# A change to a kernel

A Trainium2 kernel in Tile for eight cores. Each change is traced through the code before it is run; then its result is given, and at the end why.

## The inputs

From the reference program:

~~~python
kernel_name = 'mk_prb_d1_jaxref_r4_7eaeff'
~~~

The reference program's inputs, by name, type and shape, before any split over the cores:

~~~text
L0_attn_x: bfloat16 [2, 2048, 256]
L0_attn_means: bfloat16 [8, 256]
L0_attn_prompt_weight: bfloat16 [16, 256]
L0_attn_x_proj_weight: bfloat16 [64, 256]
L0_attn_dt_projs_weight: bfloat16 [256, 32]
L0_attn_dt_projs_bias: bfloat16 [256]
L0_attn_A_logs: bfloat16 [256, 16]
L0_attn_Ds: bfloat16 [256]
L0_ffn_w_gate: bfloat16 [256, 8]
L0_ffn_w1: bfloat16 [8, 256, 512]
L0_ffn_w3: bfloat16 [8, 256, 512]
L0_ffn_w2: bfloat16 [8, 512, 256]
~~~

## The kernel

This version passes the check below.

~~~python
from concourse import mybir
import concourse.bass as bass
from concourse.libnrt import PhysicalAddress, get_dma_mask_from_physical, logical_to_physical_core_id
from concourse.masks import make_identity, make_upper_triangular
F32 = mybir.dt.float32
BF = mybir.dt.bfloat16
I16 = mybir.dt.int16
I32 = mybir.dt.int32
A = mybir.ActivationFunctionType
ALU = mybir.AluOpType
AX = mybir.AxisListType
ET = mybir.EngineType
GROUPS = [list(range(8))]
N_CHUNK = 4
CH = 512
DA_BUFS = 12
PM_BUFS = 4
def input_shard_spec():
    q = ("core_b", "hbm")
    return {
        "L0_attn_x": ("core_a", q, None),
        "L0_attn_dt_projs_weight": (q, None),
        "L0_attn_dt_projs_bias": (q,),
        "L0_attn_A_logs": (q, None),
        "L0_attn_Ds": (q,),
    }
def kernel(tc, ins, outs):
    nc = tc.nc
    v, s, g, pe, sy = nc.vector, nc.scalar, nc.gpsimd, nc.tensor, nc.sync
    x_d = ins["L0_attn_x"]
    out = outs[0]
    pid = nc.partition_id()
    b4 = (pid // 4) * 4
    q4 = (pid % 4) * 4
    yd = nc.dram_tensor("y_all", [2048, 8, 64], BF)
    scr = nc.dram_tensor("scratch", [2, 64], BF)
    bcd = nc.dram_tensor("bc_rows", [N_CHUNK, 32, CH], BF)
    pd = nc.dram_tensor("p_rows", [8, 512], BF)
    with (
        tc.tile_pool(name="const", bufs=1) as cp,
        tc.tile_pool(name="head", bufs=1) as hp,
        tc.tile_pool(name="wts", bufs=3) as wp,
        tc.tile_pool(name="big", bufs=2) as bp,
        tc.tile_pool(name="work", bufs=3) as kp,
        tc.tile_pool(name="ps", bufs=1, space=bass.MemoryType.PSUM) as ps,
        tc.tile_pool(name="ph", bufs=4, space=bass.MemoryType.PSUM) as ph,
        tc.tile_pool(name="pa", bufs=1, space=bass.MemoryType.PSUM) as pa,
    ):
        every = cp.tile([128, 4, 8, 256], BF, name="every")
        rec_o = hp.tile([128, 8, 4, 8], BF, name="rec_o")
        rec_u = bp.tile([128, 8, 4, 64], BF, name="rec_u", tag="pm", bufs=PM_BUFS)
        rec_d = bp.tile([128, 8, 4, 64], BF, name="rec_d", tag="pm", bufs=PM_BUFS)
        with tc.collective(replica_groups=GROUPS,
                           shared_outs=[rec_o[:], rec_u[:], rec_d[:], yd.ap()[:, :, :], every[:]],
                           sems=11) as cc, tc.manual_schedule():
            body(tc, nc, ins, out, cc, pid, b4, q4, yd, bcd, pd, scr, cp, hp, wp, bp, kp, ps, ph, pa,
                 every, rec_o, rec_u, rec_d)
def body(tc, nc, ins, out, cc, pid, b4, q4, yd, bcd, pd, scr, cp, hp, wp, bp, kp, ps, ph, pa,
         every, rec_o, rec_u, rec_d):
    v, s, g, pe, sy = nc.vector, nc.scalar, nc.gpsimd, nc.tensor, nc.sync
    x_d = ins["L0_attn_x"]
    wsm = hp.tile([128, 256], BF, name="wsm")
    x_sb = cp.tile([128, 4, 256], BF, name="x_sb")
    wg = hp.tile([128, 2, 8], BF, name="wg")
    dtw = hp.tile([64, 128], BF, name="dtw")
    alog = hp.tile([128, 8], BF, name="alog")
    dtb16 = hp.tile([128, 1], BF, name="dtb16")
    ds16 = hp.tile([64, 1], BF, name="ds16")
    v.memset(dtw[:], 0.0)
    xv = x_d[0].rearrange("(j p) d -> p j d", p=128)
    sy.dma_start(out=x_sb[:, 0:2], in_=xv[:, 0:2])
    s.dma_start(out=wsm[0:64, :], in_=ins["L0_attn_x_proj_weight"][:, :])
    sy.dma_start(out=x_sb[:, 2:4], in_=xv[:, 2:4])
    s.dma_start(out=wsm[64:72, :], in_=ins["L0_attn_means"][:, :])
    s.dma_start(out=wsm[72:88, :], in_=ins["L0_attn_prompt_weight"][:, :])
    s.preload_act_table_set("natural_log_exp_and_others")
    sy.dma_start(out=wg[:], in_=ins["L0_ffn_w_gate"].rearrange("(k p) e -> p k e", p=128))
    wts = {}
    def load_w(e):
        w1 = wp.tile([128, 2, 512], BF, name="w1", tag="w1")
        w3 = wp.tile([128, 2, 512], BF, name="w3", tag="w3")
        w2 = wp.tile([128, 4, 256], BF, name="w2", tag="w2")
        sy.dma_start(out=w1[:], in_=ins["L0_ffn_w1"][e].rearrange("(k p) h -> p k h", p=128))
        sy.dma_start(out=w3[:], in_=ins["L0_ffn_w3"][e].rearrange("(k p) h -> p k h", p=128))
        sy.dma_start(out=w2[:], in_=ins["L0_ffn_w2"][e].rearrange("(k p) d -> p k d", p=128))
        wts[e] = (w1, w3, w2)
    sy.dma_start(out=dtw[:, 64:96], in_=ins["L0_attn_dt_projs_weight"][:, :])
    load_w(0)
    for h in range(2):
        sy.dma_start(out=alog[64 * h : 64 * h + 64, :], in_=ins["L0_attn_A_logs"][:, 8 * h : 8 * h + 8])
        sy.dma_start(out=dtb16[64 * h : 64 * h + 64, :], in_=ins["L0_attn_dt_projs_bias"][:].unsqueeze(1))
    sy.dma_start(out=ds16[:], in_=ins["L0_attn_Ds"][:].unsqueeze(1))
    ident = cp.tile([128, 128], BF, name="ident")
    make_identity(nc, ident[:])
    ones = hp.tile([128, 128], BF, name="ones")
    v.memset(ones[:], 1.0)
    eps = hp.tile([128, 1], F32, name="eps")
    v.memset(eps[:], 1e-5)
    ones_f = hp.tile([128, 128], F32, name="ones_f")
    v.memset(ones_f[:], 1.0)
    dmat = cp.tile([128, 64], BF, name="dmat")
    v.memset(dmat[:], 0.0)
    desc = hp.tile([128, 8], F32, name="desc")
    g.iota(out=desc[:], pattern=[[-1, 8]], base=8, channel_multiplier=0, allow_small_or_imprecise_dtypes=True)
    ranks = hp.tile([128, 8], F32, name="ranks")
    g.iota(out=ranks[:], pattern=[[1, 8]], base=0, channel_multiplier=0, allow_small_or_imprecise_dtypes=True)
    upper = hp.tile([128, 128], BF, name="upper")
    make_upper_triangular(nc, upper[:], val=1.0, diag=False)
    iota = cp.tile([128, 2048], I16, name="iota")
    g.iota(out=iota[:], pattern=[[1, 2048]], base=0, channel_multiplier=0)
    s2 = cp.tile([128, 64], BF, name="s2")
    g.tensor_tensor(out=s2[:], in0=ident[:, 0:64], in1=ident[:, 64:128], op=ALU.add)
    lu = cp.tile([128, 2, 64], BF, name="lu")
    for h in range(2):
        g.tensor_copy(out=lu[:, h], in_=ident[:, 0:64])
    wall = cp.tile([128, 2, 96], BF, name="wall")
    tps = []
    for k in range(2):
        tp = ph.tile([128, 128], BF, name="tp", tag="h")
        pe.transpose(tp[:, 0:88], wsm[0:88, 128 * k : 128 * k + 128], ident[0:88, 0:88])
        tps.append(tp)
    xT = hp.tile([128, 2, 512], BF, name="xT")
    txs = [ph.tile([128, 512], BF, name="tx", tag="h") for k in range(2)]
    for j in range(4):
        for k in range(2):
            pe.transpose(txs[k][:, 128 * j : 128 * j + 128], x_sb[:, j, 128 * k : 128 * k + 128], ident[:])
    for k in range(2):
        v.tensor_copy(out=wall[:, k, 0:88], in_=tps[k][:, 0:88])
    v.tensor_copy(out=wall[:, :, 88:96], in_=wg[:])
    for k in range(2):
        s.copy(out=xT[:, k], in_=txs[k][:])
    st = hp.tile([128, 4, 6], F32, name="st")
    mv = hp.tile([128, 4, 2], F32, name="mv")
    for j in range(2):
        v.bn_stats(out=st[:, j], in_=x_sb[:, j])
    msq = hp.tile([128, 2, 8], F32, name="msq")
    v.tensor_tensor(out=msq[:], in0=wall[:, :, 64:72], in1=wall[:, :, 64:72], op=ALU.mult)
    for j in range(2, 4):
        v.bn_stats(out=st[:, j], in_=x_sb[:, j])
    sums = ph.tile([128, 128], F32, name="sums", tag="h")
    for k in range(2):
        pe.matmul(sums[:, 0:96], ones[:], wall[:, k], start=(k == 0), stop=(k == 1))
    nrm = ph.tile([128, 128], F32, name="nrm", tag="h")
    for k in range(2):
        pe.matmul(nrm[:, 0:8], ones_f[:], msq[:, k], start=(k == 0), stop=(k == 1))
    gp = ps.tile([128, 4, 96], F32, name="gp", tag="pp")
    for j in range(4):
        for k in range(2):
            pe.matmul(gp[:, j], xT[:, k, 128 * j : 128 * j + 128], wall[:, k], start=(k == 0), stop=(k == 1))
    invn = hp.tile([128, 8], F32, name="invn")
    v.tensor_scalar(out=invn[:], in0=nrm[:, 0:8], scalar1=1e-24, scalar2=None, op0=ALU.max)
    s.activation(out=invn[:], in_=invn[:], func=A.Ln)
    s.activation(out=invn[:], in_=invn[:], func=A.Exp, scale=-0.5)
    for j in range(4):
        v.bn_aggr(out=mv[:, j], in_=st[:, j])
    sums_sb = hp.tile([128, 96], F32, name="sums_sb")
    v.tensor_copy(out=sums_sb[:], in_=sums[:, 0:96])
    nmean = hp.tile([128, 4], F32, name="nmean")
    v.tensor_scalar(out=nmean[:], in0=mv[:, :, 0], scalar1=-1.0, scalar2=None, op0=ALU.mult)
    rstd = hp.tile([128, 4], F32, name="rstd")
    s.activation(out=rstd[:], in_=mv[:, :, 1], func=A.Ln, bias=eps[:])
    s.activation(out=rstd[:], in_=rstd[:], func=A.Exp, scale=-0.5)
    sinv = hp.tile([128, 8], F32, name="sinv")
    v.tensor_tensor(out=sinv[:], in0=sums_sb[:, 64:72], in1=invn[:], op=ALU.mult)
    B48 = [128, 4, 8]
    def bc8(ap):
        return ap.unsqueeze(2).broadcast_to(B48)
    def bc4(ap):
        return ap.unsqueeze(1).broadcast_to(B48)
    sc0 = hp.tile(B48, F32, name="sc0")
    v.tensor_tensor(out=sc0[:], in0=bc8(nmean[:]), in1=bc4(sinv[:]), op=ALU.mult)
    def first_argmax(val, onehot, name):
        mx = hp.tile([128, 4], F32, name=name + "_mx")
        v.tensor_reduce(out=mx[:], in_=val, axis=AX.X, op=ALU.max)
        eq = hp.tile(B48, F32, name=name + "_eq")
        v.tensor_tensor(out=eq[:], in0=val, in1=bc8(mx[:]), op=ALU.is_ge)
        v.tensor_tensor(out=eq[:], in0=eq[:], in1=bc4(desc[:]), op=ALU.mult)
        m2 = hp.tile([128, 4], F32, name=name + "_m2")
        v.tensor_reduce(out=m2[:], in_=eq[:], axis=AX.X, op=ALU.max)
        v.tensor_tensor(out=onehot, in0=eq[:], in1=bc8(m2[:]), op=ALU.is_equal)
        return mx
    sc = hp.tile(B48, F32, name="sc")
    v.tensor_tensor(out=sc[:], in0=gp[:, :, 64:72], in1=bc4(invn[:]), op=ALU.mult)
    v.tensor_tensor(out=sc[:], in0=sc[:], in1=sc0[:], op=ALU.add)
    oh = hp.tile(B48, BF, name="oh")
    first_argmax(sc[:], oh[:], "bk")
    so, su, sd = cc.sems[0:3]
    ko = cc.remote_dma_broadcast_einops(rec_o[:], oh[:], remote_sem=so, repeat="R p j k -> S p R j k")
    xn = hp.tile([128, 4, 256], BF, name="xn")
    for j in range(4):
        v.tensor_scalar(out=xn[:, j], in0=x_sb[:, j], scalar1=nmean[:, j : j + 1], scalar2=rstd[:, j : j + 1],
                        op0=ALU.add, op1=ALU.mult)
    nmr = hp.tile([128, 4], F32, name="nmr")
    g.tensor_tensor(out=nmr[:], in0=nmean[:], in1=rstd[:], op=ALU.mult)
    f = hp.tile([128, 4, 96], F32, name="f")
    for j in range(4):
        g.tensor_scalar(out=f[:, j], in0=sums_sb[:], scalar1=nmr[:, j : j + 1], scalar2=None, op0=ALU.mult)
    cps = ph.tile([128, 128], F32, name="cps", tag="h")
    for k in range(2):
        pe.matmul(cps[0:8, 0:16], wall[:, k, 64:72], wall[:, k, 72:88], start=(k == 0), stop=(k == 1))
    cprm = hp.tile([8, 16], BF, name="cprm")
    s.copy(out=cprm[:], in_=cps[0:8, 0:16])
    to = ph.tile([128, 512], BF, name="to", tag="h")
    for j in range(4):
        pe.transpose(to[0:8, 128 * j : 128 * j + 128], oh[:, j], ident[:])
    ohT = hp.tile([8, 512], BF, name="ohT")
    s.copy(out=ohT[:], in_=to[0:8, :])
    prm = ph.tile([128, 4, 16], F32, name="prm", tag="h")
    xnT = cp.tile([128, 2, 512], BF, name="xnT")
    tns = []
    tn = ph.tile([128, 512], BF, name="tn", tag="h")
    for j in range(4):
        pe.transpose(tn[:, 128 * j : 128 * j + 128], xn[:, j, 0:128], ident[:])
    s.copy(out=xnT[:, 0], in_=tn[:])
    for j in range(4):
        pe.matmul(prm[:, j], ohT[:, 128 * j : 128 * j + 128], cprm[:], start=True, stop=True)
    tn = ph.tile([128, 512], BF, name="tn", tag="h")
    for j in range(4):
        pe.transpose(tn[:, 128 * j : 128 * j + 128], xn[:, j, 128:256], ident[:])
    s.copy(out=xnT[:, 1], in_=tn[:])
    pay_d = hp.tile([128, 4, 64], BF, name="pay_d")
    for j in range(4):
        v.scalar_tensor_tensor(out=f[:, j], in0=gp[:, j], scalar=rstd[:, j : j + 1], in1=f[:, j],
                               op0=ALU.mult, op1=ALU.add)
    v.tensor_copy(out=pay_d[:, :, 0:48], in_=f[:, :, 0:48])
    v.tensor_tensor(out=pay_d[:, :, 48:64], in0=f[:, :, 48:64], in1=prm[:], op=ALU.add)
    kd = cc.remote_dma_broadcast_einops(rec_d[:], pay_d[:], remote_sem=sd, repeat="R p j c -> S p R j c")
    pay_u = bp.tile([128, 8, 4, 64], BF, name="pay_u", tag="pm", bufs=PM_BUFS)
    for h in range(2):
        v.tensor_copy(out=pay_u[:, 4 * h : 4 * h + 4], in_=xn[:].rearrange("p j (q c) -> p q j c", q=4))
    ku = cc.remote_dma_broadcast_einops(
        rec_u[:].rearrange("p r j c -> p r (j c)"),
        pay_u[:].rearrange("p r j c -> p (r j c)"),
        remote_sem=su, rearrange="R p (S f) -> S p R f")
    sy.dma_start(out=scr.ap()[0:1, :], in_=pay_u[0:1, 0, 0, :])
    load_w(1)
    lg = f[:, :, 88:96]
    pms, pps, feats, bcs, deltas, dus, das, hhs, hcs, yps, zps, zas = ({} for _ in range(12))
    PG = 4
    def build_p(cs, t):
        w = CH * len(cs)
        grp = 2048 // w
        if t % grp == 0:
            pms[cs, t // grp] = bp.tile([128, grp, w], BF, name="pm", tag="pm", bufs=PM_BUFS)
        v.tensor_scalar(out=pms[cs, t // grp][:, t % grp], in0=iota[:, CH * cs[0] : CH * cs[0] + w],
                        scalar1=pos[:, t : t + 1], scalar2=None, op0=ALU.is_equal)
    def permute(cs, t):
        grp = 2048 // (CH * len(cs))
        for i, c in enumerate(cs):
            if t == 0:
                pool, tag = (ps, "pp") if i == 0 else (ph, "h")
                pps[c] = pool.tile([128, CH], F32, name="pp", tag=tag)
            pe.matmul(pps[c][:], feat_t[:, t], pms[cs, t // grp][:, t % grp, CH * i : CH * i + CH],
                      start=(t == 0), stop=(t == 15))
    def featcopy(c):
        feats[c] = bp.tile([128, CH], BF, name="feat", tag="feat", bufs=4)
        s.copy(out=feats[c][:], in_=pps[c][:])
        sy.dma_start(out=bcd.ap()[c], in_=feats[c][96:128, :])
    def load_bc(c):
        for half in range(2):
            for o, nm in ((0, "bb"), (16, "cb")):
                t = bp.tile([128, PG, CH], BF, name=nm, tag=nm, bufs=4)
                for h in range(2):
                    r0 = o + 8 * h + PG * half
                    sy.dma_start(out=t[64 * h : 64 * h + 64],
                                 in_=bcd.ap()[c, r0 : r0 + PG, :].unsqueeze(0).broadcast_to([64, PG, CH]))
                bcs[c, nm, half] = t
    def softplus_a(c):
        zps[c] = ph.tile([128, CH], F32, name="zp", tag="h")
        pe.matmul(zps[c][:], ldelta[:].rearrange("p h d -> p (h d)"), feats[c][:], start=True, stop=True)
        za = kp.tile([128, CH], F32, name="za", tag="za", bufs=2)
        v.tensor_scalar(out=za[:], in0=zps[c][:], scalar1=dtb[:], scalar2=20.0, op0=ALU.add, op1=ALU.min)
        s.activation(out=za[:], in_=za[:], func=A.Exp)
        s.activation(out=za[:], in_=za[:], func=A.Ln, bias=1.0)
        zas[c] = za
    def softplus_b(c):
        up = ph.tile([128, CH], F32, name="up", tag="h")
        pe.matmul(up[:], lu[:].rearrange("p h d -> p (h d)"), feats[c][:], start=True, stop=True)
        deltas[c] = bp.tile([128, CH], F32, name="delta", tag="delta")
        v.scalar_tensor_tensor(out=deltas[c][:], in0=zps[c][:], scalar=dtb[:], in1=zas[c][:], op0=ALU.add, op1=ALU.max)
        dus[c] = bp.tile([128, CH], BF, name="du", tag="du")
        v.tensor_tensor(out=dus[c][:], in0=deltas[c][:], in1=up[:], op=ALU.mult)
    def expo(c, n):
        das[c, n] = kp.tile([128, CH], F32, name="da", tag="da", bufs=DA_BUFS)
        s.activation(out=das[c, n][:], in_=deltas[c][:], func=A.Exp, scale=aneg[:, n : n + 1])
    dbs = {}
    def bmul(c, half):
        dbs[c, half] = kp.tile([128, PG, CH], BF, name="db", tag="db", bufs=1)
        v.tensor_tensor(out=dbs[c, half][:], in0=dus[c][:].unsqueeze(1).broadcast_to([128, PG, CH]),
                        in1=bcs[c, "bb", half][:], op=ALU.mult)
    def scan(c, n):
        half, i = divmod(n, PG)
        if i == 0:
            hhs[c, half] = bp.tile([128, PG, CH], BF, name="hh", tag="hh", bufs=3)
        v.tensor_tensor_scan(out=hhs[c, half][:, i], data0=das[c, n][:], data1=dbs[c, half][:, i],
                             initial=0.0 if c == 0 else hhs[c - 1, half][:, i, CH - 1 : CH],
                             op0=ALU.mult, op1=ALU.add)
    def cmul(c, half, lo=0, hi=PG):
        if lo == 0:
            hcs[c, half] = kp.tile([128, PG, CH], BF, name="hc", tag="hc", bufs=1)
        v.tensor_tensor(out=hcs[c, half][:, lo:hi], in0=hhs[c, half][:, lo:hi], in1=bcs[c, "cb", half][:, lo:hi],
                        op=ALU.mult)
    def reduce_n(c, n):
        if n == 0:
            yps[c] = ps.tile([128, 4, 64], F32, name="yp", tag="yp")
            for t in range(4):
                pe.matmul(yps[c][:, t], feats[c][:, 128 * t : 128 * t + 128], dmat[:], start=(t == 0), stop=False,
                          skip_group_check=True)
        for t in range(4):
            pe.matmul(yps[c][:, t], hcs[c, n // PG][:, n % PG, 128 * t : 128 * t + 128], s2[:], start=False,
                      stop=(n == 7), skip_group_check=True)
    y_sems = []
    def send_y(c):
        ysb = kp.tile([128, 4, 64], BF, name="ysb", tag="ysb", bufs=2)
        s.copy(out=ysb[:], in_=yps[c][:])
        inc = cc.remote_dma_broadcast_einops(
            yd.ap()[CH * c : CH * c + CH].rearrange("(t p) r d -> p t r d", p=128), ysb[:], remote_sem=cc.sems[3 + c],
            repeat="R p t d -> S p t R d", exact_deps=True)
        y_sems.append((cc.sems[3 + c], inc))
    yacc = [pa.tile([128, 2, 256], F32, name=f"yacc{i}") for i in range(2)]
    xf = hp.tile([128, 4, 256], F32, name="xf")
    xps, h13, ggs = {}, {}, {}
    def make_xp(e):
        xps[e] = kp.tile([128, 2, 512], BF, name="xp", tag="xp", bufs=2)
        for k in range(2):
            g.tensor_tensor(out=xps[e][:, k], in0=xnT[:, k], in1=pb[:, e], op=ALU.mult)
    def ffn_in(e, m):
        w1, w3, _ = wts[e]
        xp = xnT if e == 0 else xps[e]
        h1 = ph.tile([128, 512], F32, name="h1", tag="h")
        h3 = ph.tile([128, 512], F32, name="h3", tag="h")
        for k in range(2):
            pe.matmul(h1[:], w1[:, k, 128 * m : 128 * m + 128], xnT[:, k], start=(k == 0), stop=(k == 1))
        for k in range(2):
            pe.matmul(h3[:], w3[:, k, 128 * m : 128 * m + 128], xp[:, k], start=(k == 0), stop=(k == 1))
        h13[e, m] = h1, h3
    def ffn_act(e, m):
        h1, h3 = h13[e, m]
        g1 = kp.tile([128, 512], BF, name="g1", tag="g1")
        s.activation(out=g1[:], in_=h1[:], func=A.Silu)
        h3c = kp.tile([128, 512], BF, name="h3c", tag="h3c")
        s.copy(out=h3c[:], in_=h3[:])
        ggs[e, m] = kp.tile([128, 512], BF, name="gg", tag="gg")
        g.tensor_tensor(out=ggs[e, m][:], in0=g1[:], in1=h3c[:], op=ALU.mult)
    def ffn_out(e, m):
        for j in range(4):
            pe.matmul(yacc[j // 2][:, j % 2], ggs[e, m][:, 128 * j : 128 * j + 128], wts[e][2][:, m],
                      start=(e in (0, 1) and m == 0 and j % 2 == 0), stop=(e in (0, 7) and m == 3),
                      skip_group_check=True)
    ffn_in(0, 0)
    cc.wait_inc(so, ko, acquire=[rec_o[:]])
    oh16 = hp.tile([128, 8, 16], BF, name="oh16")
    v.tensor_copy(out=oh16[:].rearrange("p k (r j) -> p r j k", r=4), in_=rec_o[:, bass.ds(b4, 4)])
    oh_f = oh16[:].rearrange("p k t -> p (k t)")
    tot = ph.tile([128, 128], F32, name="tot", tag="h")
    pe.matmul(tot[:], ones[:], oh_f, start=True, stop=True)
    cnt = ph.tile([128, 128], F32, name="cnt", tag="h")
    pe.matmul(cnt[:], upper[:], oh_f, start=True, stop=True)
    ffn_act(0, 0)
    ffn_in(0, 1)
    base = hp.tile([128, 128], F32, name="base")
    v.tensor_tensor_scan(out=base[:], data0=ones_f[:], data1=tot[:], initial=0.0, op0=ALU.mult, op1=ALU.add)
    v.tensor_tensor(out=base[:], in0=base[:], in1=tot[:], op=ALU.subtract)
    v.tensor_tensor(out=base[:], in0=base[:], in1=cnt[:], op=ALU.add)
    v.tensor_tensor(out=base[:], in0=base[:], in1=oh_f, op=ALU.mult)
    pos = cp.tile([128, 16], F32, name="pos")
    v.tensor_reduce(out=pos[:], in_=base[:].rearrange("p (k t) -> p t k", k=8), axis=AX.X, op=ALU.add)
    feat_t = cp.tile([128, 16, 128], BF, name="feat_t")
    fv = feat_t[:].rearrange("p (r j) c -> p r j c", r=4)
    cc.wait_inc(sd, kd, acquire=[rec_d[:]])
    s.copy(out=fv[:, :, :, 64:128], in_=rec_d[:, bass.ds(b4, 4)])
    cc.wait_inc(su, ku, acquire=[rec_u[:]])
    v.tensor_copy(out=fv[:, :, :, 0:64], in_=rec_u[:, bass.ds(b4, 4)])
    ffn_act(0, 1)
    ffn_out(0, 0)
    ffn_in(0, 2)
    ffn_act(0, 2)
    ffn_out(0, 1)
    ffn_in(0, 3)
    ffn_act(0, 3)
    ldelta = cp.tile([128, 2, 64], BF, name="ldelta")
    tp = ph.tile([128, 128], BF, name="tp", tag="h")
    pe.transpose(tp[:, 0:64], dtw[:, :], ident[0:64, 0:64])
    for h in range(2):
        s.copy(out=ldelta[:, h], in_=tp[:, 0:64])
    dtb = cp.tile([128, 1], F32, name="dtb")
    g.tensor_copy(out=dtb[:], in_=dtb16[:])
    aneg = cp.tile([128, 8], F32, name="aneg")
    dsf = hp.tile([64, 1], F32, name="dsf")
    g.tensor_copy(out=dsf[:], in_=ds16[:])
    g.tensor_scalar(out=dmat[0:64, :], in0=ident[0:64, 0:64], scalar1=dsf[:], scalar2=None, op0=ALU.mult)
    for t in range(16):
        build_p((0,), t)
        permute((0,), t)
        if t == 1:
            ffn_out(0, 2)
        if t == 4:
            ffn_out(0, 3)
    s.preload_act_table_set("natural_log_exp_and_others")
    s.activation(out=aneg[:], in_=alog[:], func=A.Exp)
    g.tensor_scalar(out=aneg[:], in0=aneg[:], scalar1=-1.0, scalar2=None, op0=ALU.mult)
    oh1 = hp.tile(B48, F32, name="oh1")
    m1 = first_argmax(lg, oh1[:], "g1")
    featcopy(0)
    load_bc(0)
    softplus_a(0)
    lg2 = hp.tile(B48, F32, name="lg2")
    v.scalar_tensor_tensor(out=lg2[:], in0=oh1[:], scalar=-1e30, in1=lg, op0=ALU.mult, op1=ALU.add)
    oh2 = hp.tile(B48, F32, name="oh2")
    m2 = first_argmax(lg2[:], oh2[:], "g2")
    ex = hp.tile([128, 4], F32, name="ex")
    v.tensor_tensor(out=ex[:], in0=m2[:], in1=m1[:], op=ALU.subtract)
    s.activation(out=ex[:], in_=ex[:], func=A.Exp)
    softplus_b(0)
    for n in range(8):
        expo(0, n)
    p1 = hp.tile([128, 4], F32, name="p1")
    v.tensor_scalar(out=p1[:], in0=ex[:], scalar1=1.0, scalar2=None, op0=ALU.add)
    v.reciprocal(out=p1[:], in_=p1[:])
    p2 = hp.tile([128, 4], F32, name="p2")
    v.tensor_tensor(out=p2[:], in0=ex[:], in1=p1[:], op=ALU.mult)
    v.tensor_tensor(out=oh1[:], in0=oh1[:], in1=bc8(p1[:]), op=ALU.mult)
    v.tensor_tensor(out=oh2[:], in0=oh2[:], in1=bc8(p2[:]), op=ALU.mult)
    pg = hp.tile(B48, BF, name="pg")
    v.tensor_tensor(out=pg[:], in0=oh1[:], in1=oh2[:], op=ALU.add)
    pgf = hp.tile([128, 4], F32, name="pgf")
    v.tensor_tensor(out=pgf[:], in0=oh1[:, :, 0], in1=oh2[:, :, 0], op=ALU.add)
    tg = ph.tile([128, 512], BF, name="tg", tag="h")
    for j in range(4):
        pe.transpose(tg[0:8, 128 * j : 128 * j + 128], pg[:, j], ident[:])
    pT = hp.tile([8, 512], BF, name="pT")
    s.copy(out=pT[:], in_=tg[0:8, :])
    sy.dma_start(out=pd.ap()[:, :], in_=pT[:])
    pb = cp.tile([128, 8, 512], BF, name="pb")
    sy.dma_start(out=pb[:, 1:8], in_=pd.ap()[1:8, :].unsqueeze(0).broadcast_to([128, 7, 512]))
    load_w(2)
    for j in range(4):
        v.scalar_tensor_tensor(out=xf[:, j], in0=yacc[j // 2][:, j % 2], scalar=pgf[:, j : j + 1], in1=x_sb[:, j],
                               op0=ALU.mult, op1=ALU.add)
    make_xp(1)
    units = [(e, m) for e in range(1, 8) for m in range(4)]
    counts = [8, 6, 6, 8]
    nxt = 0
    pend = []
    def unit_start(i):
        ffn_in(*units[i])
        e, m = units[i]
        if m == 0 and e + 1 < 8:
            make_xp(e + 1)
    def unit_finish(i):
        ffn_out(*units[i])
        e, m = units[i]
        if m == 3 and e + 2 < 8:
            load_w(e + 2) if e + 2 not in wts else None
    for c in range(N_CHUNK):
        lo, cnt_u = sum(counts[:c]), counts[c]
        acted = 0
        bmul(c, 0)
        unit_start(lo)
        for n in range(8):
            if n == 4:
                bmul(c, 1)
            scan(c, n)
            if n == 4:
                cmul(c, 0)
                for k in range(4):
                    reduce_n(c, k)
            if c == 0:
                cs = (1,) if n < 4 else (2, 3)
                for t in range(4 * (n % 4), 4 * (n % 4) + 4):
                    build_p(cs, t)
                    permute(cs, t)
                if n % 4 == 3:
                    for cx in cs:
                        featcopy(cx)
            upto = min(cnt_u, 2 * (n + 1))
            while acted < upto:
                i = lo + acted
                if acted + 1 < cnt_u:
                    unit_start(i + 1)
                ffn_act(*units[i])
                if acted > 0:
                    unit_finish(i - 1)
                acted += 1
                if acted == cnt_u:
                    unit_finish(i)
            if n == 2 and c > 0:
                send_y(c - 1)
            if c + 1 < N_CHUNK:
                if n == 4 and c == 0:
                    load_bc(1)
                if n == 5:
                    s.preload_act_table_set("natural_log_exp_and_others")
                    softplus_a(c + 1)
                if n == 6:
                    softplus_b(c + 1)
                    for k in range(8):
                        expo(c + 1, k)
        if c + 1 == N_CHUNK:
            for k in range(2):
                cmul(c, 1, 2 * k, 2 * k + 2)
                for n in range(2 * k, 2 * k + 2):
                    reduce_n(c, PG + n)
        else:
            cmul(c, 1)
            for k in range(4):
                reduce_n(c, 4 + k)
        if c + 2 < N_CHUNK:
            load_bc(c + 2)
    send_y(N_CHUNK - 1)
    bt = hp.tile([128, 1], F32, name="bt")
    v.tensor_copy(out=bt[:], in_=ranks[:, bass.ds(pid, 1)])
    v.tensor_scalar(out=bt[:], in0=bt[:], scalar1=4.0, scalar2=None, op0=ALU.is_ge)
    idx = cp.tile([128, 4], I32, name="idx")
    idf = hp.tile([128, 4], F32, name="idf")
    v.tensor_scalar(out=idf[:], in0=pos[:, bass.ds(q4, 4)], scalar1=2.0, scalar2=bt[:], op0=ALU.mult, op1=ALU.add)
    v.tensor_copy(out=idx[:], in_=idf[:])
    for j in range(4):
        v.tensor_tensor(out=xf[:, j], in0=xf[:, j], in1=yacc[j // 2][:, j % 2], op=ALU.add)
    for sem, inc in y_sems:
        cc.wait_inc(sem, inc, acquire=[yd.ap()[:, :, :]])
    fin = hp.tile([128, 4, 256], BF, name="fin")
    yrows = yd.ap().rearrange("s (b q) d -> (s b) (q d)", b=2)
    for j in range(4):
        yg = kp.tile([128, 256], BF, name="yg", tag="yg", bufs=4)
        g.indirect_dma_start(out=yg[:], out_offset=None, in_=yrows,
                             in_offset=bass.IndirectOffsetOnAxis(ap=idx[:, j : j + 1], axis=0))
        v.tensor_tensor(out=fin[:, j], in0=xf[:, j], in1=yg[:], op=ALU.add)
    ov = out.rearrange("b (q j p) d -> j p (b q) d", q=4, j=4, p=128)
    incs = [0] * 4
    for j in range(4):
        incs[j] += cc.remote_dma_broadcast_einops(every[:, j], fin[:, j], remote_sem=cc.sems[7 + j],
                                                  repeat="R p d -> S p R d")
    for j in range(4):
        cc.wait_inc(cc.sems[7 + j], incs[j], acquire=[every[:, j]])
        sy.dma_start(out=ov[j], in_=every[:, j])
~~~

## The check

Each version is built for the chip and then run in the instruction-level simulator with its race detector on. The run must end, and the outputs must be finite and agree with the reference within bounds. A version can fail by a data race, a semaphore race, a deadlock, NaN or inf, wrong values, a read of memory that it has not written, or a refusal by the build. The simulator fills memory that was never written with NaN and refuses most reads of bytes that still belong to an earlier tile. Tile gives a tile its slot at its first write; tiles of one tag take their slots in the order in which the code first writes them, while other ready work may be reordered; a deadlock over slots is found when the kernel is built. The race detector takes semaphore waits and drains, with what follows from them, as order. Queue order serves between TensorE's matmuls and transposes, except in the row-tile case below; on another engine it does not order a compute instruction's write after an earlier compute instruction's read, whatever the distance. It also counts as data races, when nothing orders them, two engines on one PSUM bank and 32-partition quadrant, reads included; two matmuls from different row tiles of one tiling mode into one bank and quadrant; and two Pool instructions in which different Q7 cores both read or both write the same 16 partitions, the cores being counted from each operand's start partition. A wait on an engine's compute instruction covers its earlier compute instructions. Most reads of SBUF or PSUM bytes last written under another tensor's name are refused, padding included.

## Change 1, to the kernel above

~~~diff
--- before.py
+++ after.py
@@ -34,6 +34,7 @@
     q4 = (pid % 4) * 4
     yd = nc.dram_tensor("y_all", [2048, 8, 64], BF)
     scr = nc.dram_tensor("scratch", [2, 64], BF)
+    xs = nc.dram_tensor("x_sorted", [2048, 128], BF)
     bcd = nc.dram_tensor("bc_rows", [N_CHUNK, 32, CH], BF)
     pd = nc.dram_tensor("p_rows", [8, 512], BF)
     with (
@@ -53,9 +54,9 @@
         with tc.collective(replica_groups=GROUPS,
                            shared_outs=[rec_o[:], rec_u[:], rec_d[:], yd.ap()[:, :, :], every[:]],
                            sems=11) as cc, tc.manual_schedule():
-            body(tc, nc, ins, out, cc, pid, b4, q4, yd, bcd, pd, scr, cp, hp, wp, bp, kp, ps, ph, pa,
+            body(tc, nc, ins, out, cc, pid, b4, q4, yd, bcd, pd, scr, xs, cp, hp, wp, bp, kp, ps, ph, pa,
                  every, rec_o, rec_u, rec_d)
-def body(tc, nc, ins, out, cc, pid, b4, q4, yd, bcd, pd, scr, cp, hp, wp, bp, kp, ps, ph, pa,
+def body(tc, nc, ins, out, cc, pid, b4, q4, yd, bcd, pd, scr, xs, cp, hp, wp, bp, kp, ps, ph, pa,
          every, rec_o, rec_u, rec_d):
     v, s, g, pe, sy = nc.vector, nc.scalar, nc.gpsimd, nc.tensor, nc.sync
     x_d = ins["L0_attn_x"]
@@ -85,7 +86,6 @@
         sy.dma_start(out=w2[:], in_=ins["L0_ffn_w2"][e].rearrange("(k p) d -> p k d", p=128))
         wts[e] = (w1, w3, w2)
     sy.dma_start(out=dtw[:, 64:96], in_=ins["L0_attn_dt_projs_weight"][:, :])
-    load_w(0)
     for h in range(2):
         sy.dma_start(out=alog[64 * h : 64 * h + 64, :], in_=ins["L0_attn_A_logs"][:, 8 * h : 8 * h + 8])
         sy.dma_start(out=dtb16[64 * h : 64 * h + 64, :], in_=ins["L0_attn_dt_projs_bias"][:].unsqueeze(1))
@@ -113,6 +113,8 @@
     lu = cp.tile([128, 2, 64], BF, name="lu")
     for h in range(2):
         g.tensor_copy(out=lu[:, h], in_=ident[:, 0:64])
+    selp = cp.tile([8, 128], BF, name="selp")
+    g.tensor_copy(out=selp[:], in_=ident[0:8, 0:1].broadcast_to([8, 128]))
     wall = cp.tile([128, 2, 96], BF, name="wall")
     tps = []
     for k in range(2):
@@ -186,15 +188,23 @@
     first_argmax(sc[:], oh[:], "bk")
     so, su, sd = cc.sems[0:3]
     ko = cc.remote_dma_broadcast_einops(rec_o[:], oh[:], remote_sem=so, repeat="R p j k -> S p R j k")
+    pay_u = bp.tile([128, 8, 4, 64], BF, name="pay_u", tag="pm", bufs=PM_BUFS)
     xn = hp.tile([128, 4, 256], BF, name="xn")
     for j in range(4):
         v.tensor_scalar(out=xn[:, j], in0=x_sb[:, j], scalar1=nmean[:, j : j + 1], scalar2=rstd[:, j : j + 1],
                         op0=ALU.add, op1=ALU.mult)
+    xn_v = xn[:].rearrange("p j (q c) -> p q j c", q=4)
+    v.tensor_copy(out=pay_u[:, 0:4], in_=xn_v)
     nmr = hp.tile([128, 4], F32, name="nmr")
     g.tensor_tensor(out=nmr[:], in0=nmean[:], in1=rstd[:], op=ALU.mult)
     f = hp.tile([128, 4, 96], F32, name="f")
     for j in range(4):
         g.tensor_scalar(out=f[:, j], in0=sums_sb[:], scalar1=nmr[:, j : j + 1], scalar2=None, op0=ALU.mult)
+    g.tensor_copy(out=pay_u[:, 4:8], in_=xn_v)
+    ku = cc.remote_dma_broadcast_einops(
+        rec_u[:].rearrange("p r j c -> p r (j c)"),
+        pay_u[:].rearrange("p r j c -> p (r j c)"),
+        remote_sem=su, rearrange="R p (S f) -> S p R f")
     cps = ph.tile([128, 128], F32, name="cps", tag="h")
     for k in range(2):
         pe.matmul(cps[0:8, 0:16], wall[:, k, 64:72], wall[:, k, 72:88], start=(k == 0), stop=(k == 1))
@@ -225,15 +235,9 @@
     v.tensor_copy(out=pay_d[:, :, 0:48], in_=f[:, :, 0:48])
     v.tensor_tensor(out=pay_d[:, :, 48:64], in0=f[:, :, 48:64], in1=prm[:], op=ALU.add)
     kd = cc.remote_dma_broadcast_einops(rec_d[:], pay_d[:], remote_sem=sd, repeat="R p j c -> S p R j c")
-    pay_u = bp.tile([128, 8, 4, 64], BF, name="pay_u", tag="pm", bufs=PM_BUFS)
-    for h in range(2):
-        v.tensor_copy(out=pay_u[:, 4 * h : 4 * h + 4], in_=xn[:].rearrange("p j (q c) -> p q j c", q=4))
-    ku = cc.remote_dma_broadcast_einops(
-        rec_u[:].rearrange("p r j c -> p r (j c)"),
-        pay_u[:].rearrange("p r j c -> p (r j c)"),
-        remote_sem=su, rearrange="R p (S f) -> S p R f")
-    sy.dma_start(out=scr.ap()[0:1, :], in_=pay_u[0:1, 0, 0, :])
-    load_w(1)
+    sy.dma_start(out=scr.ap()[0:1, :], in_=pay_d[0:1, 0, :])
+    for e in range(3):
+        load_w(e)
     lg = f[:, :, 88:96]
     pms, pps, feats, bcs, deltas, dus, das, hhs, hcs, yps, zps, zas = ({} for _ in range(12))
     PG = 4
@@ -252,8 +256,12 @@
                 pps[c] = pool.tile([128, CH], F32, name="pp", tag=tag)
             pe.matmul(pps[c][:], feat_t[:, t], pms[cs, t // grp][:, t % grp, CH * i : CH * i + CH],
                       start=(t == 0), stop=(t == 15))
-    def featcopy(c):
-        feats[c] = bp.tile([128, CH], BF, name="feat", tag="feat", bufs=4)
+    def feature(c):
+        if c > 0:
+            pps[c] = ps.tile([128, CH], BF, name="pp", tag="pp")
+            for i in range(4):
+                pe.transpose(pps[c][:, 128 * i : 128 * i + 128], xsr[:, 4 * (c - 1) + i], ident[:])
+        feats[c] = bp.tile([128, CH], BF, name="feat", tag="feat", bufs=3)
         s.copy(out=feats[c][:], in_=pps[c][:])
         sy.dma_start(out=bcd.ap()[c], in_=feats[c][96:128, :])
     def load_bc(c):
@@ -265,19 +273,23 @@
                     sy.dma_start(out=t[64 * h : 64 * h + 64],
                                  in_=bcd.ap()[c, r0 : r0 + PG, :].unsqueeze(0).broadcast_to([64, PG, CH]))
                 bcs[c, nm, half] = t
+    def zmat(c):
+        zp = ps.tile([128, CH], F32, name="zp", tag="pp")
+        pe.matmul(zp[:], ldelta[:].rearrange("p h d -> p (h d)"), feats[c][:], start=True, stop=True)
+        return zp
     def softplus_a(c):
-        zps[c] = ph.tile([128, CH], F32, name="zp", tag="h")
-        pe.matmul(zps[c][:], ldelta[:].rearrange("p h d -> p (h d)"), feats[c][:], start=True, stop=True)
-        za = kp.tile([128, CH], F32, name="za", tag="za", bufs=2)
-        v.tensor_scalar(out=za[:], in0=zps[c][:], scalar1=dtb[:], scalar2=20.0, op0=ALU.add, op1=ALU.min)
-        s.activation(out=za[:], in_=za[:], func=A.Exp)
-        s.activation(out=za[:], in_=za[:], func=A.Ln, bias=1.0)
-        zas[c] = za
+        zp = zmat(c)
+        zas[c] = kp.tile([128, CH], F32, name="za", tag="za", bufs=2)
+        v.tensor_scalar(out=zas[c][:], in0=zp[:], scalar1=dtb[:], scalar2=20.0, op0=ALU.add, op1=ALU.min)
+    def softplus_act(c):
+        s.activation(out=zas[c][:], in_=zas[c][:], func=A.Exp)
+        s.activation(out=zas[c][:], in_=zas[c][:], func=A.Ln, bias=1.0)
     def softplus_b(c):
-        up = ph.tile([128, CH], F32, name="up", tag="h")
+        zp = zmat(c)
+        deltas[c] = bp.tile([128, CH], F32, name="delta", tag="delta")
+        v.scalar_tensor_tensor(out=deltas[c][:], in0=zp[:], scalar=dtb[:], in1=zas[c][:], op0=ALU.add, op1=ALU.max)
+        up = ps.tile([128, CH], F32, name="up", tag="pp")
         pe.matmul(up[:], lu[:].rearrange("p h d -> p (h d)"), feats[c][:], start=True, stop=True)
-        deltas[c] = bp.tile([128, CH], F32, name="delta", tag="delta")
-        v.scalar_tensor_tensor(out=deltas[c][:], in0=zps[c][:], scalar=dtb[:], in1=zas[c][:], op0=ALU.add, op1=ALU.max)
         dus[c] = bp.tile([128, CH], BF, name="du", tag="du")
         v.tensor_tensor(out=dus[c][:], in0=deltas[c][:], in1=up[:], op=ALU.mult)
     def expo(c, n):
@@ -320,34 +332,41 @@
     yacc = [pa.tile([128, 2, 256], F32, name=f"yacc{i}") for i in range(2)]
     xf = hp.tile([128, 4, 256], F32, name="xf")
     xps, h13, ggs = {}, {}, {}
-    def make_xp(e):
+    def make_xp(e, src=None):
         xps[e] = kp.tile([128, 2, 512], BF, name="xp", tag="xp", bufs=2)
         for k in range(2):
-            g.tensor_tensor(out=xps[e][:, k], in0=xnT[:, k], in1=pb[:, e], op=ALU.mult)
+            if src is None:
+                g.tensor_tensor(out=xps[e][:, k], in0=xnT[:, k], in1=pb[:, e], op=ALU.mult)
+            else:
+                v.tensor_tensor(out=xps[e][:, k], in0=xnT[:, k], in1=src, op=ALU.mult)
     def ffn_in(e, m):
         w1, w3, _ = wts[e]
-        xp = xnT if e == 0 else xps[e]
-        h1 = ph.tile([128, 512], F32, name="h1", tag="h")
         h3 = ph.tile([128, 512], F32, name="h3", tag="h")
         for k in range(2):
+            pe.matmul(h3[:], w3[:, k, 128 * m : 128 * m + 128], xps[e][:, k], start=(k == 0), stop=(k == 1))
+        h1 = ph.tile([128, 512], F32, name="h1", tag="h")
+        for k in range(2):
             pe.matmul(h1[:], w1[:, k, 128 * m : 128 * m + 128], xnT[:, k], start=(k == 0), stop=(k == 1))
-        for k in range(2):
-            pe.matmul(h3[:], w3[:, k, 128 * m : 128 * m + 128], xp[:, k], start=(k == 0), stop=(k == 1))
         h13[e, m] = h1, h3
-    def ffn_act(e, m):
-        h1, h3 = h13[e, m]
-        g1 = kp.tile([128, 512], BF, name="g1", tag="g1")
-        s.activation(out=g1[:], in_=h1[:], func=A.Silu)
-        h3c = kp.tile([128, 512], BF, name="h3c", tag="h3c")
-        s.copy(out=h3c[:], in_=h3[:])
+    h3cs = {}
+    def ffn_copy(e, m):
+        h3cs[e, m] = kp.tile([128, 512], BF, name="h3c", tag="h3c", bufs=4)
+        s.copy(out=h3cs[e, m][:], in_=h13[e, m][1][:])
+    def ffn_silu(e, m):
+        g1 = kp.tile([128, 512], BF, name="g1", tag="g1", bufs=3)
+        s.activation(out=g1[:], in_=h13[e, m][0][:], func=A.Silu)
         ggs[e, m] = kp.tile([128, 512], BF, name="gg", tag="gg")
-        g.tensor_tensor(out=ggs[e, m][:], in0=g1[:], in1=h3c[:], op=ALU.mult)
+        g.tensor_tensor(out=ggs[e, m][:], in0=g1[:], in1=h3cs[e, m][:], op=ALU.mult)
     def ffn_out(e, m):
         for j in range(4):
             pe.matmul(yacc[j // 2][:, j % 2], ggs[e, m][:, 128 * j : 128 * j + 128], wts[e][2][:, m],
-                      start=(e in (0, 1) and m == 0 and j % 2 == 0), stop=(e in (0, 7) and m == 3),
+                      start=(e == 0 and m == 0 and j % 2 == 0), stop=(e == 7 and m == 3),
                       skip_group_check=True)
-    ffn_in(0, 0)
+    def warm(k):
+        wt = ph.tile([128, 512], F32, name="wt", tag="h")
+        for _ in range(k):
+            pe.matmul(wt[:], ident[:], xnT[:, 0], start=True, stop=True)
+    warm(3)
     cc.wait_inc(so, ko, acquire=[rec_o[:]])
     oh16 = hp.tile([128, 8, 16], BF, name="oh16")
     v.tensor_copy(out=oh16[:].rearrange("p k (r j) -> p r j k", r=4), in_=rec_o[:, bass.ds(b4, 4)])
@@ -356,8 +375,7 @@
     pe.matmul(tot[:], ones[:], oh_f, start=True, stop=True)
     cnt = ph.tile([128, 128], F32, name="cnt", tag="h")
     pe.matmul(cnt[:], upper[:], oh_f, start=True, stop=True)
-    ffn_act(0, 0)
-    ffn_in(0, 1)
+    warm(6)
     base = hp.tile([128, 128], F32, name="base")
     v.tensor_tensor_scan(out=base[:], data0=ones_f[:], data1=tot[:], initial=0.0, op0=ALU.mult, op1=ALU.add)
     v.tensor_tensor(out=base[:], in0=base[:], in1=tot[:], op=ALU.subtract)
@@ -365,19 +383,14 @@
     v.tensor_tensor(out=base[:], in0=base[:], in1=oh_f, op=ALU.mult)
     pos = cp.tile([128, 16], F32, name="pos")
     v.tensor_reduce(out=pos[:], in_=base[:].rearrange("p (k t) -> p t k", k=8), axis=AX.X, op=ALU.add)
+    idx16 = cp.tile([128, 16], I32, name="idx16")
+    v.tensor_copy(out=idx16[:], in_=pos[:])
     feat_t = cp.tile([128, 16, 128], BF, name="feat_t")
     fv = feat_t[:].rearrange("p (r j) c -> p r j c", r=4)
     cc.wait_inc(sd, kd, acquire=[rec_d[:]])
     s.copy(out=fv[:, :, :, 64:128], in_=rec_d[:, bass.ds(b4, 4)])
     cc.wait_inc(su, ku, acquire=[rec_u[:]])
     v.tensor_copy(out=fv[:, :, :, 0:64], in_=rec_u[:, bass.ds(b4, 4)])
-    ffn_act(0, 1)
-    ffn_out(0, 0)
-    ffn_in(0, 2)
-    ffn_act(0, 2)
-    ffn_out(0, 1)
-    ffn_in(0, 3)
-    ffn_act(0, 3)
     ldelta = cp.tile([128, 2, 64], BF, name="ldelta")
     tp = ph.tile([128, 128], BF, name="tp", tag="h")
     pe.transpose(tp[:, 0:64], dtw[:, :], ident[0:64, 0:64])
@@ -389,21 +402,24 @@
     dsf = hp.tile([64, 1], F32, name="dsf")
     g.tensor_copy(out=dsf[:], in_=ds16[:])
     g.tensor_scalar(out=dmat[0:64, :], in0=ident[0:64, 0:64], scalar1=dsf[:], scalar2=None, op0=ALU.mult)
+    scatters = []
+    for t in range(16):
+        i = g.indirect_dma_start(out=xs.ap(), out_offset=bass.IndirectOffsetOnAxis(ap=idx16[:, t : t + 1], axis=0),
+                                 in_=feat_t[:, t], in_offset=None)
+        for o in scatters:
+            tc.declare_no_dep(i.ins, o, reason="positions are distinct, so the rows are disjoint")
+        scatters.append(i.ins)
     for t in range(16):
         build_p((0,), t)
         permute((0,), t)
-        if t == 1:
-            ffn_out(0, 2)
-        if t == 4:
-            ffn_out(0, 3)
-    s.preload_act_table_set("natural_log_exp_and_others")
     s.activation(out=aneg[:], in_=alog[:], func=A.Exp)
-    g.tensor_scalar(out=aneg[:], in0=aneg[:], scalar1=-1.0, scalar2=None, op0=ALU.mult)
+    s.mul(out=aneg[:], in_=aneg[:], mul=-1.0)
     oh1 = hp.tile(B48, F32, name="oh1")
     m1 = first_argmax(lg, oh1[:], "g1")
-    featcopy(0)
+    feature(0)
     load_bc(0)
     softplus_a(0)
+    softplus_act(0)
     lg2 = hp.tile(B48, F32, name="lg2")
     v.scalar_tensor_tensor(out=lg2[:], in0=oh1[:], scalar=-1e30, in1=lg, op0=ALU.mult, op1=ALU.add)
     oh2 = hp.tile(B48, F32, name="oh2")
@@ -414,49 +430,71 @@
     softplus_b(0)
     for n in range(8):
         expo(0, n)
-    p1 = hp.tile([128, 4], F32, name="p1")
-    v.tensor_scalar(out=p1[:], in0=ex[:], scalar1=1.0, scalar2=None, op0=ALU.add)
-    v.reciprocal(out=p1[:], in_=p1[:])
-    p2 = hp.tile([128, 4], F32, name="p2")
-    v.tensor_tensor(out=p2[:], in0=ex[:], in1=p1[:], op=ALU.mult)
-    v.tensor_tensor(out=oh1[:], in0=oh1[:], in1=bc8(p1[:]), op=ALU.mult)
-    v.tensor_tensor(out=oh2[:], in0=oh2[:], in1=bc8(p2[:]), op=ALU.mult)
-    pg = hp.tile(B48, BF, name="pg")
-    v.tensor_tensor(out=pg[:], in0=oh1[:], in1=oh2[:], op=ALU.add)
-    pgf = hp.tile([128, 4], F32, name="pgf")
-    v.tensor_tensor(out=pgf[:], in0=oh1[:, :, 0], in1=oh2[:, :, 0], op=ALU.add)
-    tg = ph.tile([128, 512], BF, name="tg", tag="h")
-    for j in range(4):
-        pe.transpose(tg[0:8, 128 * j : 128 * j + 128], pg[:, j], ident[:])
-    pT = hp.tile([8, 512], BF, name="pT")
-    s.copy(out=pT[:], in_=tg[0:8, :])
-    sy.dma_start(out=pd.ap()[:, :], in_=pT[:])
+        if n == 3:
+            p1 = hp.tile([128, 4], F32, name="p1")
+            v.tensor_scalar(out=p1[:], in0=ex[:], scalar1=1.0, scalar2=None, op0=ALU.add)
+            v.reciprocal(out=p1[:], in_=p1[:])
+            p2 = hp.tile([128, 4], F32, name="p2")
+            v.tensor_tensor(out=p2[:], in0=ex[:], in1=p1[:], op=ALU.mult)
+            v.tensor_tensor(out=oh1[:], in0=oh1[:], in1=bc8(p1[:]), op=ALU.mult)
+            v.tensor_tensor(out=oh2[:], in0=oh2[:], in1=bc8(p2[:]), op=ALU.mult)
+            pg = hp.tile(B48, BF, name="pg")
+            v.tensor_tensor(out=pg[:], in0=oh1[:], in1=oh2[:], op=ALU.add)
+            tg = ph.tile([128, 512], BF, name="tg", tag="h")
+            for j in range(4):
+                pe.transpose(tg[0:8, 128 * j : 128 * j + 128], pg[:, j], ident[:])
+            pT = hp.tile([8, 512], BF, name="pT")
+            s.copy(out=pT[:], in_=tg[0:8, :])
+            sy.dma_start(out=pd.ap()[:, :], in_=pT[:])
+            pbc = ph.tile([128, 512], F32, name="pbc", tag="h")
+            pe.matmul(pbc[:], selp[:], pT[:], start=True, stop=True)
+            make_xp(0, pbc[:])
     pb = cp.tile([128, 8, 512], BF, name="pb")
-    sy.dma_start(out=pb[:, 1:8], in_=pd.ap()[1:8, :].unsqueeze(0).broadcast_to([128, 7, 512]))
-    load_w(2)
-    for j in range(4):
-        v.scalar_tensor_tensor(out=xf[:, j], in0=yacc[j // 2][:, j % 2], scalar=pgf[:, j : j + 1], in1=x_sb[:, j],
-                               op0=ALU.mult, op1=ALU.add)
+    sy.dma_start(out=pb[:, 1:3], in_=pd.ap()[1:3, :].unsqueeze(0).broadcast_to([128, 2, 512]))
+    sy.dma_start(out=pb[:, 3:8], in_=pd.ap()[3:8, :].unsqueeze(0).broadcast_to([128, 5, 512]))
+    xsr = cp.tile([128, 12, 128], BF, name="xsr")
+    for c in range(1, N_CHUNK):
+        sy.dma_start(out=xsr[:, 4 * c - 4 : 4 * c],
+                     in_=xs.ap()[CH * c : CH * c + CH].rearrange("(t p) c -> p t c", p=128))
     make_xp(1)
-    units = [(e, m) for e in range(1, 8) for m in range(4)]
-    counts = [8, 6, 6, 8]
-    nxt = 0
-    pend = []
-    def unit_start(i):
-        ffn_in(*units[i])
-        e, m = units[i]
-        if m == 0 and e + 1 < 8:
-            make_xp(e + 1)
-    def unit_finish(i):
-        ffn_out(*units[i])
-        e, m = units[i]
-        if m == 3 and e + 2 < 8:
-            load_w(e + 2) if e + 2 not in wts else None
+    units = [(e, m) for e in range(8) for m in range(4)]
+    counts = [8, 8, 8, 8]
     for c in range(N_CHUNK):
-        lo, cnt_u = sum(counts[:c]), counts[c]
-        acted = 0
+        us = units[sum(counts[:c]) : sum(counts[: c + 1])]
+        if c > 0:
+            softplus_b(c)
         bmul(c, 0)
-        unit_start(lo)
+        for i in range(3):
+            ffn_in(*us[i])
+        if c > 0:
+            for n in range(8):
+                expo(c, n)
+                if n in (2, 4, 6):
+                    ffn_copy(*us[n // 2 - 1])
+            send_y(c - 1)
+        else:
+            for i in range(3):
+                ffn_copy(*us[i])
+        fin_u = []
+        def finish(i):
+            ffn_out(*us[i])
+            e, m = us[i]
+            if m == 3:
+                if e + 3 < 8:
+                    load_w(e + 3)
+                if e + 2 < 8:
+                    make_xp(e + 2)
+        done = 0
+        def unit(i):
+            if i >= 3:
+                ffn_copy(*us[i])
+            ffn_silu(*us[i])
+            if i + 3 < len(us):
+                ffn_in(*us[i + 3])
+            if i > 0:
+                finish(i - 1)
+            if i + 1 == len(us):
+                finish(i)
         for n in range(8):
             if n == 4:
                 bmul(c, 1)
@@ -465,48 +503,27 @@
                 cmul(c, 0)
                 for k in range(4):
                     reduce_n(c, k)
-            if c == 0:
-                cs = (1,) if n < 4 else (2, 3)
-                for t in range(4 * (n % 4), 4 * (n % 4) + 4):
-                    build_p(cs, t)
-                    permute(cs, t)
-                if n % 4 == 3:
-                    for cx in cs:
-                        featcopy(cx)
-            upto = min(cnt_u, 2 * (n + 1))
-            while acted < upto:
-                i = lo + acted
-                if acted + 1 < cnt_u:
-                    unit_start(i + 1)
-                ffn_act(*units[i])
-                if acted > 0:
-                    unit_finish(i - 1)
-                acted += 1
-                if acted == cnt_u:
-                    unit_finish(i)
-            if n == 2 and c > 0:
-                send_y(c - 1)
-            if c + 1 < N_CHUNK:
-                if n == 4 and c == 0:
-                    load_bc(1)
-                if n == 5:
-                    s.preload_act_table_set("natural_log_exp_and_others")
-                    softplus_a(c + 1)
-                if n == 6:
-                    softplus_b(c + 1)
-                    for k in range(8):
-                        expo(c + 1, k)
-        if c + 1 == N_CHUNK:
+            if n == 5 and c + 1 < N_CHUNK:
+                softplus_a(c + 1)
+            for i in range(2 * (n - 2), 2 * (n - 2) + 2):
+                if 0 <= i < len(us):
+                    unit(i)
+            if n == 3 and c + 1 < N_CHUNK:
+                feature(c + 1)
+                load_bc(c + 1)
+        for i in range(12, len(us)):
+            unit(i)
+        if c + 1 < N_CHUNK:
+            s.preload_act_table_set("natural_log_exp_and_others")
+            softplus_act(c + 1)
+            cmul(c, 1)
+            for k in range(4):
+                reduce_n(c, 4 + k)
+        else:
             for k in range(2):
                 cmul(c, 1, 2 * k, 2 * k + 2)
                 for n in range(2 * k, 2 * k + 2):
                     reduce_n(c, PG + n)
-        else:
-            cmul(c, 1)
-            for k in range(4):
-                reduce_n(c, 4 + k)
-        if c + 2 < N_CHUNK:
-            load_bc(c + 2)
     send_y(N_CHUNK - 1)
     bt = hp.tile([128, 1], F32, name="bt")
     v.tensor_copy(out=bt[:], in_=ranks[:, bass.ds(pid, 1)])
@@ -516,7 +533,7 @@
     v.tensor_scalar(out=idf[:], in0=pos[:, bass.ds(q4, 4)], scalar1=2.0, scalar2=bt[:], op0=ALU.mult, op1=ALU.add)
     v.tensor_copy(out=idx[:], in_=idf[:])
     for j in range(4):
-        v.tensor_tensor(out=xf[:, j], in0=xf[:, j], in1=yacc[j // 2][:, j % 2], op=ALU.add)
+        v.tensor_tensor(out=xf[:, j], in0=x_sb[:, j], in1=yacc[j // 2][:, j % 2], op=ALU.add)
     for sem, inc in y_sems:
         cc.wait_inc(sem, inc, acquire=[yd.ap()[:, :, :]])
     fin = hp.tile([128, 4, 256], BF, name="fin")
~~~

### Trace

1. Hunks in order.
 - A DRAM tensor `xs` [2048,128] BF is added and passed to `body`.
 - The early `load_w(0)` goes; `for e in range(3)` loads tags w1/w3/w2 (3 slots each).
 - `selp` [8,128] BF is written by Pool.
 - `pay_u` and its broadcast move ahead of `pay_d`; Pool writes its second half. The `scr` DMA reads `pay_d`.
 - `featcopy` becomes `feature`, with BF transposes into tag "pp" for c>0; feat has 3 slots.
 - `softplus_*` moves from tag "h" to "pp", and z is computed twice.
 - `make_xp` gets a `src`. `ffn_in` makes h3 before h1. `ffn_act` splits into `ffn_copy` and `ffn_silu`; h3c has 4 slots, g1 3. `ffn_out` starts only at e=0 and stops only at e=7.
 - `warm` is added. The early expert-0 units go.
 - `idx16` and 16 scatters into `xs` are added, with `declare_no_dep`.
 - Aneg's negation moves to ScalarE. Routing weights move inside the expo loop, with `pbc` in "h".
 - `pb` loads split 2+5, and `xsr` [128,12,128] is loaded.
 - The main loop keeps three `ffn_in` ahead; `xf` now comes from `x_sb`.

2. PSUM space. Pool `ps` holds tags pp and yp, 1 bank each; `ph` holds 4; `pa` holds yacc0 and yacc1. That is 8 banks of 8. The BF transpose tile of 512 columns is 1 KiB per partition and fits.

3. Does `pay_u` collide with tag "pm"? First writes are rec_u, rec_d, pay_u, then `pms` tiles, with 4 slots. Moving pay_u earlier keeps that order. xn is written by VectorE before Pool's copy reads it, and Tile orders that cross-engine read. The payload holds xn twice, as before.

4. `selp` copies `ident[0:8, 0:1]`, which is 1 in row 0 and 0 in rows 1 to 7. `pbc = selp.T @ pT` therefore gives row 0 of pT on all 128 partitions, expert 0's gate. `make_xp(0, pbc[:])` runs on VectorE with one PSUM and one SBUF input, which is legal. Experts 1 and 2 use `pb[:, 1:3]`, and 3 to 7 use `pb[:, 3:8]`; all indices used are written.

5. Accumulation. Gating enters through xp in h3 for expert 0 too, so dropping `pgf` agrees. For yacc, `start` is true at e=0, m=0, j=0 and j=2: one clear per bank. j=1 and j=3 find clear bits and overwrite. `xf = x_sb + yacc` is then the residual plus all experts.

6. Scatter. Positions pos come from a full stable count over 16×128 tokens, so the 2048 rows are distinct and the waived dependencies cover disjoint bytes. Chunk c reads rows 512c to 512c+511, `(t p)` into `xsr[:, 4(c-1)+t]`. `feature(c)` transposes `xsr[:, 4*(c-1)+i]`, giving feature by position, the same layout as the permutation matmul. The loads of `xs` keep their dependency on the scatters, since only scatter pairs are waived.

7. Tag "pp" has 1 slot: gp, pps[0], zp, zp, up, then pps[1], zp, and so on. Each is consumed before the next is first written: gp by the `f` instructions, pps[0] by `s.copy`, zp by VectorE. No tile here is needed after its successor starts.

8. Weights: three slots hold e=0,1,2. `load_w(3)` is issued at `finish(3)`, after `ffn_out(0,3)`. xp has 2 slots: `make_xp(2)` comes at the same point, after `ffn_in(0,3)`, and xps[0] is free. Both close.

9. Tag "h" in the main loop, 4 slots. Each `ffn_in` takes two: h3, freed by `ffn_copy`, and h1, freed by `ffn_silu`. For c=0, `ffn_in` 0, 1, 2 ask for six. h3_0, h1_0, h3_1, h1_1 fill the slots; h3_2 waits for copy 0 and h1_2 for copy 1. ScalarE's following work is copies 0, 1, 2, and copy 2 needs only h3_2, which the h3-first order puts ahead of h1_2. The start is possible, leaving h1_0, h1_1, h1_2 live.

10. At n=2, `unit(0)` runs silu 0 and `ffn_in(3)`: live h1_1, h1_2, h3_3, h1_3. `unit(1)` runs silu 1, and `ffn_in(4)` puts h3_4 in h1_1's place; h1_4 waits for silu 2.

11. At n=3, `unit(2)` runs silu 2, so h1_4 gets a slot: live h3_3, h1_3, h3_4, h1_4. `ffn_in(5)` then waits. `unit(3)` runs copy 3 and silu 3, so h3_5 and h1_5 enter: live h3_4, h1_4, h3_5, h1_5. `ffn_in(6)` comes next on TensorE, and its h3_6 can start only after copy 4, the first instruction to free any of those four.

12. Where is copy 4? In `unit(4)`, at n=4. Between stands `if n == 3 and c + 1 < N_CHUNK: feature(c + 1)`. It places four `pe.transpose` into `pps[1]` behind `ffn_in(6)` and `finish(2)` on TensorE, and `s.copy(out=feats[c][:], in_=pps[c][:])` ahead of copy 4 on ScalarE.

13. The cycle: h3_6's matmul waits for copy 4; copy 4 stands behind the `feats[1]` copy on ScalarE; that copy waits for the transposes; they stand behind h3_6's matmul on TensorE. Could g1, gg or h3c slots let copy 4 pass? They only add waits. Could h3_6 use another bank? Tag "h" has only four slots, and those four tiles are still unread. The Trainium skill's page "TensorE: Matmul & The Clock Gate" says TensorE pulls only LDWEIGHTS ahead and MATMULs keep program order, and "PSUM — Partial Sum Buffer" says ScalarE's queue is strict FIFO. So the chip does not undo it.

14. Could build-time scheduling undo it? The body runs under `tc.manual_schedule()`, whose text is not printed. If it keeps each engine's written order, the cycle is certain at c=0, n=3. If it kept one global written order, h3_2 in step 9 would already ask for a slot freed only later. A scheduler that lifts the transposes over the blocked matmuls would escape. The replaced code never held more than four tiles: units ran one ahead, and pps[3] came at n≥4, after all 8 units of chunk 0 were acted.

15. Remaining: `warm` tiles are written from `ident` and a written `xnT` and are never read, so their slots free at once. `das` has 12 slots; expo(c,4) reuses das(c-1,0), already scanned. yp is freed by `send_y(c-1)` before `reduce_n(c,0)`. SBUF growth is about 3.4 KB, chiefly xsr.

16. Weighing: data paths, layouts and sums hold. The one fault is the slot cycle of steps 11 to 13, met in the first chunk on each engine's written order, before any output. The forecast is a deadlock over tag "h", most likely reported at build; the residual doubt is the reordering freedom of step 14.

Verdict before the run: it deadlocks (chance of passing: 20 in 100).

### Result

The version deadlocked.

~~~text
concourse.bass_interp.DeadlockException: Deadlock detected!
Tile h3_643 (needed by I-644, InstMatmult from kernel.py::346) is waiting for a slot of tag 'h' of pool 'ph' (bufs=4); all of that tag's slots are held by h1_615, h1_630, h3_612, h3_627.
If the tiles on a line above must be live at the same time, raise bufs= for their tag or give some of them another tag.
Core 0, ins I-645, InstMatmult from kernel.py::346 deadlocked waiting for instruction I-644, InstMatmult from kernel.py::346 to start in instruction I-645
Core 0, ins I-647, InstMatmult from kernel.py::349 deadlocked waiting for instruction I-644, InstMatmult from kernel.py::346 to start in instruction I-647
Core 0, ins I-647, InstMatmult from kernel.py::349 deadlocked waiting for instruction I-645, InstMatmult from kernel.py::346 to start in instruction I-647
Core 0, ins I-648, InstMatmult from kernel.py::349 deadlocked waiting for instruction I-647, InstMatmult from kernel.py::349 to start in instruction I-648
Core 0, ins I-649, InstMatmult from kernel.py::362 deadlocked waiting for instruction I-648, InstMatmult from kernel.py::349 to start in instruction I-649
Core 0, ins I-650, InstMatmult from kernel.py::362 deadlocked waiting for instruction I-649, InstMatmult from kernel.py::362 to start in instruction I-650
Core 0, ins I-651, InstMatmult from kernel.py::362 deadlocked waiting for instruction I-650, InstMatmult from kernel.py::362 to start in instruction I-651
Core 0, ins I-654, InstMatmult from kernel.py::263 deadlocked waiting for instruction I-652, InstMatmult from kernels/tile_own_b
~~~

## Trying a fix

Steps 11 to 13 found this fault. `h3_643` is the h3 of `ffn_in(6)`; `h3_612`, `h1_615`, `h3_627` and `h1_630` are the tiles of units 4 and 5, and the transposes at line 263 queue behind. `feature(c + 1)` must follow `unit(5)`, whose copy and silu serve the last `ffn_in`.

~~~diff
--- before.py
+++ after.py
@@ -509,5 +509,5 @@
                 if 0 <= i < len(us):
                     unit(i)
-            if n == 3 and c + 1 < N_CHUNK:
+            if n == 4 and c + 1 < N_CHUNK:
                 feature(c + 1)
                 load_bc(c + 1)
~~~

After `unit(5)` no `ffn_in` of the chunk waits for a ScalarE instruction written later: `ffn_in(6)` needs copy and silu 4, `ffn_in(7)` copy and silu 5. The transposes can then run, and `softplus_a(c + 1)` at n=5 still follows `feats[c + 1]`. Tag "pp" keeps its order, and no space is added. What remains is a fault hidden by the deadlock, chiefly a race over the scatters whose mutual order is waived. Chance of passing: 80 in 100.

The patched version passed the check.

The run confirms that moving `feature(c + 1)` and `load_bc(c + 1)` behind `unit(5)` cures the cycle; the patched version was not run on a chip. The feared scatter race was not reported. In "`feature(c + 1)` must follow `unit(5)`" the "must" is too strong: by the code a place before `unit(0)` also has its copies written. Both calls lose two units of lead over the next chunk.

## Why change 1 failed

The deciding rule comes from the code and the message: a tile needs a free slot of its tag at its first write, and each engine kept its written order. The printout breaks off before the ScalarE link, which comes from the code. Before the change units ran one ahead, so at most four tiles of the tag were wanted at once and no later copy had to free a slot.

On a chip. The build stops while the instructions are being ordered, so no program exists and nothing reaches a chip.

The trace in hindsight. The forecast was right, and its cause is the real one. Steps 11 to 13 decided it and hold: the live set, and the order of `ffn_in(6)`, `finish(2)` and the transposes, are as the message shows them. The patched version, which moves only the later work, passed.

Step 14 left open how `tc.manual_schedule()` orders work, since its text is not printed. The result settles that for this code: the build got past h3_2, so it did not demand one global written order, and the transposes were not lifted over the blocked matmuls. Neither run named a second fault.

To carry over. When a change runs matmul units further ahead through one PSUM tag, list the live tiles at each new first write. Then check that the instruction freeing the next slot does not stand, on its own engine, behind work that waits for the blocked matmul.
